# A change to a kernel

A Trainium2 kernel in raw Bass. Each change is traced through the code before it is run; then its result is given, and at the end why.

## The inputs

From the reference program:

~~~python
kernel_name = 'mk_gnn_resnorm_d1_gnn_r8_773186'
_drawn_inputs = setup_inputs
def setup_inputs(seed: int=0):
    np.random.seed(seed)
    _w = jnp.asarray
    def _rec_inputs():
        import jax
        import jax.numpy as jnp
        _gk = jax.random.key(seed)
        x = -0.000202 + 1 * jax.random.normal(jax.random.fold_in(_gk, 1), (6250, 128), jnp.float32)
        _s = jax.random.randint(jax.random.fold_in(_gk, 2), (50000,), 0, 6250, jnp.int32)
        _d = jax.random.randint(jax.random.fold_in(_gk, 3), (50000,), 0, 6250, jnp.int32)
        _loop = jnp.arange(6250, dtype=jnp.int32)
        src = jnp.concatenate([_s, _d, _loop])
        dst = jnp.concatenate([_d, _s, _loop])
        _o = jnp.argsort(dst, stable=True)
        src = src[_o]
        dst = dst[_o]
        edge_type_8 = jax.random.randint(jax.random.fold_in(_gk, 12), (106250,), 0, 8, jnp.int32)
        return (x, src, dst, edge_type_8)
    x, src, dst, edge_type_8 = _rec_inputs()
    def _L0_gnn_setup():
        import jax, jax.numpy as jnp
        import numpy as np
        N = 6250
        E = 200000
        D = 128
        R = 8
        L = 3
        def _rgcn_layer(x, src, dst, edge_type, W, W_root, b):
            n = x.shape[0]
            out = x @ W_root + b
            x_src = x[src]
            for r in range(R):
                mask = (edge_type == r).astype(x.dtype)
                agg = jax.ops.segment_sum(x_src * mask[:, None], dst, num_segments=n)
                cnt = jax.ops.segment_sum(mask, dst, num_segments=n)
                mean = agg / jnp.maximum(cnt, 1.0)[:, None]
                out = out + mean @ W[r]
            return out
        key = jax.random.key(seed)
        ks = jax.random.split(key, 6)
        x = jax.random.normal(ks[0], (N, D), dtype=jnp.float32)
        edge_index = jax.random.randint(ks[1], (2, E), 0, N)
        edge_type = jax.random.randint(ks[2], (E,), 0, R)
        scale = 1.0 / np.sqrt(D)
        Ws = jax.random.normal(ks[3], (L, R, D, D), dtype=jnp.float32) * scale
        W_roots = jax.random.normal(ks[4], (L, D, D), dtype=jnp.float32) * scale
        bs = jnp.zeros((L, D), dtype=jnp.float32)
        return {'x': x, 'edge_index': edge_index, 'edge_type': edge_type, 'Ws': Ws, 'W_roots': W_roots, 'bs': bs}
    _L0_gnn_all = _L0_gnn_setup()
    _L0_gnn_in = {k: v for k, v in _L0_gnn_all.items() if k in ('Ws', 'W_roots', 'bs')}
    del _L0_gnn_all
    return {'x': x, 'src': src, 'dst': dst, 'edge_type_8': edge_type_8, 'L0_gnn_Ws': _L0_gnn_in['Ws'], 'L0_gnn_W_roots': _L0_gnn_in['W_roots'], 'L0_gnn_bs': _L0_gnn_in['bs']}
def setup_inputs(seed=0):
    import zlib
    import numpy as np
    out = dict(_drawn_inputs(seed))
    spreads = {'L0_gnn_bs': (0.0, 0.1)}
    factors = {}
    for name, (base, spread) in spreads.items():
        noise = np.random.default_rng([zlib.crc32(name.encode()), seed]).standard_normal(out[name].shape)
        drawn = base * np.exp(spread * noise) if base else spread * noise
        out[name] = jnp.asarray(drawn.astype(out[name].dtype))
    for name, factor in factors.items():
        out[name] = (out[name] * factor).astype(out[name].dtype)
    return out
~~~

## The kernel

This version passes the check below. Parts that the changes do not touch are left out, as marked.

~~~python
from contextlib import ExitStack
import concourse.bass as bass
from concourse import mybir
F32 = mybir.dt.float32
BF16 = mybir.dt.bfloat16
I32 = mybir.dt.int32
ALU = mybir.AluOpType
ACT = mybir.ActivationFunctionType
AX = mybir.AxisListType
N = 6250
E = 106250
D = 128
R = 8
L = 3
P = 128
EPS = 1e-5
RAW = -(-E // (P * P))
FULL = E // (P * P)
TAIL = (E - FULL * P * P) // P
REST = E - FULL * P * P - TAIL * P
CH = 32
GT = 4
G = CH // GT
PAIR = 2 * GT
NI = -(-E // (P * CH))
assert NI % 2 == 0
NT = NI * CH
WIN = 16
KEYS = R * WIN
BUCKETS = -(-N // WIN)
BWIN = 32
CT = 8
PARTS = 3
NO_TYPE = 2000
BLK = 512
NB = -(-N // BLK)
NS = -(-N // P)
TB = BLK // P
NTAIL = N - (NS - 1) * P
NPAD = N + WIN
BPAD = BUCKETS + BWIN
def rgcn(nc, x, src, dst, typ, Ws, Wr, bs, out, table):
    with ExitStack() as ctx:
        def sb(name, shape, dt):
            return ctx.enter_context(nc.sbuf_tensor(name, shape, dt))
        def sem(name):
            return ctx.enter_context(nc.semaphore(name))
        def pair(name):
            return [sem(f"{name}{i}") for i in range(2)]
        ident = sb("ident", [P, P], F32)
        ident_bf = sb("ident_bf", [P, P], BF16)
        zeros = sb("zeros", [P, P], BF16)
        iota_1 = sb("iota_1", [P, P], F32)
        iota_bf = sb("iota_bf", [P, P, CT], BF16)
# ... lines 55 to 58 left out
        low_bkt = sb("low_bkt", [P, RAW], F32)
        src_t = sb("src_t", [P, RAW * P], I32)
        rel_t = sb("rel_t", [P, RAW * P], F32)
        typ_t = sb("typ_t", [P, RAW * P], F32)
        cell_t = sb("cell_t", [P, RAW * P], BF16)
        brel_t = sb("brel_t", [P, RAW * P], F32)
        rel_k = sb("rel_k", [P, NT], F32)
        brel_k = sb("brel_k", [P, NT + CH], F32)
        crel_k = rel_k
        crel_bf = sb("crel_bf", [P, NT], BF16)
        key = sb("key", [P, NT], F32)
        weight = sb("weight", [P, NT + CH], F32)
        base_f = sb("base_f", [1, RAW * P], F32)
        span_f = sb("span_f", [1, RAW * P], F32)
        bucket_f = brel_k[0:1, 0:NT]
        over_f = key[0:1, :]
        reach_f = weight[0:1, 0:NT]
        first_f = sb("first_f", [1, NI], F32)
        count_k = sb("count_k", [1, NI + 1], I32)
        base_0 = sb("base_0", [1, NT + CH], I32)
        base_k = sb("base_k", [1, NT + CH], I32)
        bucket_0 = sb("bucket_0", [1, NT + CH], I32)
        bucket_k = sb("bucket_k", [1, NT + CH], I32)
        span_i = sb("span_i", [1, 5], I32)
        passes = sb("passes", [1, 2], I32)
        idx = sb("idx", [P, 2, G, GT], I32)
        ring = sb("ring", [P, 2, G, GT, D], F32)
        onehot = sb("onehot", [P, 2, GT, KEYS], F32)
        oh_cell = sb("oh_cell", [P, 2, P, GT], BF16)
        count_cell = sb("count_cell", [P, 2, P, CT], BF16)
        count_bkt = sb("count_bkt", [P, 2, BWIN, CH], BF16)
        oh_cell_t = sb("oh_cell_t", [P, 2, GT * P], BF16)
        oh_bkt = sb("oh_bkt", [P, CH, 2], BF16)
        picked = sb("picked", [P, CH, 2, PARTS], F32)
        sums = sb("sums", [D, 2, R, PAIR, WIN], F32)
        inverse = sb("inverse", [P, BPAD], F32)
        inv_rest = sb("inv_rest", [P, BPAD], F32)
        inv_parts = sb("inv_parts", [P, BPAD, PARTS], BF16)
        with ExitStack() as early:
            def sb_early(name, shape, dt):
                return early.enter_context(nc.sbuf_tensor(name, shape, dt))
# ... lines 100 to 109 left out
        x_rows = out_t[:, :].rearrange("p (t d) -> p t d", d=D)
# ... lines 111 to 119 left out
        ps_a = [ctx.enter_context(nc.psum_tensor(f"ps_a{i}", [P, BLK], F32)) for i in range(2)]
        ps_o = [ctx.enter_context(nc.psum_tensor(f"ps_o{i}", [P, BLK], F32)) for i in range(2)]
        ps_r = [ctx.enter_context(nc.psum_tensor(f"ps_r{i}", [P, BLK], F32)) for i in range(2)]
        ps_c = ps_a
        ps_w = ctx.enter_context(nc.psum_tensor("ps_w", [P, BLK], F32))
        dst_in = sem("dst_in")
        typ_in = sem("typ_in")
        src_in = sem("src_in")
        x_in = sem("x_in")
        w_in = sem("w_in")
        table_in = sem("table_in")
# ... lines 131 to 148 left out
        windows_free = sem("windows_free")
        cell_full = pair("cell_full")
        cell_free = pair("cell_free")
        turned_full = pair("turned_full")
        turned_free = pair("turned_free")
        windows_full = sem("windows_full")
        weights_full = sem("weights_full")
        weights_free = sem("weights_free")
        h_ready = sem("h_ready")
        w_ready = sem("w_ready")
        w_used = sem("w_used")
        root_added = sem("root_added")
        sums_ready = [sem(f"sums_ready_{e}") for e in ("pe", "act")]
        rows_full = pair("rows_full")
        table_ready = sem("table_ready")
        idx_full = [[sem(f"idx_full{h}_{q}") for q in range(G)] for h in range(2)]
        gathered = [[sem(f"gathered{h}_{q}") for q in range(G)] for h in range(2)]
# ... lines 166 to 185 left out
        def take(eng, credit):
            eng.wait_ge(credit, 1)
            eng.sem_inc(credit, -1)
        def load_value(eng, ap, lo, hi, why):
            _, v = nc.values_load_multi_w_load_instructions(
                ap, engines=[eng.engine], min_val=lo, max_val=hi, skip_runtime_bounds_check_because=why)
            return v
        def load_passes(eng):
            return load_value(eng, passes[0:1, 0:1], 1, BUCKETS + 1, "a span of nodes over the window")[0]
        def load_bases(eng, start, n):
            return load_value(eng, base_k[0:1, bass.ds(start, n)], 0, N, "the chip clamps them to N")
        def load_buckets(eng, start, n):
            return load_value(eng, bucket_k[0:1, bass.ds(start, n)], 0, BUCKETS,
                              "the chip clamps them to the number of buckets")
        def block_cols(n):
            return min(BLK, N - n * BLK)
        def tile_rows(n):
            return min(P, N - n * P)
        def blocks_of(n):
            return range(n * TB, min((n + 1) * TB, NS))
        block = ctx.enter_context(nc.Block())
        @block.sync
        def _(sp):
            cut = FULL * P * P
            sp.wait_ge(raw_cleared, 3)
            for raw, flat, landed in ((raw_dst, dst, dst_in), (raw_typ, typ, typ_in), (raw_src, src, src_in)):
                sp.dma_start(raw[:, 0:FULL, :], flat[0:cut].rearrange("(b p e) -> p b e", p=P, e=P))\
# ... lines 213 to 218 left out
                if raw is raw_dst:
                    sp.dma_start(raw[TAIL:TAIL + 1, FULL, REST:P],
                                 flat[E - (P - REST):E].rearrange("(p e) -> p e", p=1)).then_inc(landed, 16)
                    for tile in range(TAIL + 1, NT - FULL * P):
                        sp.dma_start(raw[tile:tile + 1, FULL, :],
                                     flat[E - P:E].rearrange("(p e) -> p e", p=1)).then_inc(landed, 16)
            def load_weights(layer, landed):
                sp.dma_start(w_rel[:, :, :], Ws[bass.ds(layer, 1), :, :, :].rearrange("l r k d -> k (l r) d"))\
                  .then_inc(w_in, 16)
                sp.dma_start(w_root[:, :], Wr[bass.ds(layer, 1), :, :].rearrange("l k d -> (l k) d"))\
                  .then_inc(w_in, 16)
                sp.dma_start(bias[:, :], bs[bass.ds(layer, 1), :].rearrange("l d -> d l"))\
                  .then_inc(w_in, 16)
                sp.wait_ge(w_in, landed)
                sp.sem_inc(w_ready, 1)
            load_weights(0, 48)
            with sp.Fori(1, L) as layer:
                take(sp, w_used)
                load_weights(layer, layer * 48 + 48)
                for n in range(NB):
                    take(sp, rows_full[n % 2])
                    lo, cols = n * BLK, block_cols(n)
                    if cols == BLK:
                        sp.dma_start(table[lo:lo + BLK, :].rearrange("(t p) d -> p t d", p=P),
                                     rows[:, n * TB:(n + 1) * TB, :]).then_inc(table_in, 16)
                    else:
                        sp.dma_start(table[lo:N, :], rows[0:cols, n * TB, :]).then_inc(table_in, 16)
                sp.wait_ge(table_in, layer * (16 * NB))
                sp.sem_inc(table_ready, 1)
            take(sp, h_free)
            whole = (NS - 1) * P
            sp.dma_start(x_again[:, 0:NS - 1, :], x[0:whole, :].rearrange("(t p) d -> p t d", p=P))\
              .then_inc(x_in, 16)
            sp.dma_start(x_again[0:NTAIL, NS - 1, :], x[whole:N, :]).then_inc(x_in, 16)
            for n in range(NB):
                take(sp, out_full)
                lo, cols = n * BLK, block_cols(n)
                if cols == BLK:
                    sp.dma_start(out[lo:lo + BLK, :].rearrange("(t p) d -> p t d", p=P),
                                 rows[:, n * TB:(n + 1) * TB, :]).then_inc(out_in, 16)
                else:
                    sp.dma_start(out[lo:N, :], rows[0:cols, n * TB, :]).then_inc(out_in, 16)
            sp.wait_ge(out_in, 16 * NB)
        @block.gpsimd
        def _(pool):
# ... lines 264 to 272 left out
            def gather_pass(source):
                with pool.Fori(0, NI // 2):
                    for h in range(2):
                        for q in range(G):
                            take(pool, idx_full[h][q])
                            for t in range(GT):
                                nc.gpsimd.indirect_dma_start(
                                    out=ring[:, h, q, t, :], out_offset=None, in_=source,
                                    in_offset=bass.IndirectOffsetOnAxis(ap=idx[:, h, q, t:t + 1], axis=0))\
                                  .then_inc(gathered[h][q], 16)
            take(pool, passes_ready[2])
            count_of = load_passes(pool)
# ... lines 285 to 291 left out
        def _(dve):
            def done(ins):
                ins.then_inc(dve_step, 1)
                dve.wait_ge(dve_step, 1)
                dve.sem_inc(dve_step, -1)
            dve.wait_ge(dst_in, 16 * (4 + NT - FULL * P - TAIL - 1))
            nc.vector.tensor_scalar(bkt_i[:, :, :], raw_dst[:, :, :], WIN.bit_length() - 1, None,
                                    ALU.arith_shift_right)
# ... lines 300 to 327 left out
            for row in (base_f, span_f):
                for b in range(2):
                    lo, hi = b * BLK, min((b + 1) * BLK, RAW * P)
                    take(dve, r_full_dve[b])
                    done(nc.vector.tensor_copy(row[0:1, lo:hi], ps_r[b][0:1, 0:hi - lo]))
                    dve.sem_inc(r_free[b], 1)
            done(nc.vector.tensor_copy(base_0[:, :], base_f[:, 0:NT + CH]))
            nc.vector.tensor_scalar(bucket_0[:, :], base_0[:, :], WIN.bit_length() - 1, None,
                                    ALU.arith_shift_right)
            done(nc.vector.tensor_reduce(span_i[0:1, 0:1], span_f[0:1, :], AX.X, ALU.max))
            done(nc.vector.tensor_scalar(span_i[0:1, 1:2], span_i[0:1, 0:1], WIN.bit_length() - 1, None,
                                         ALU.arith_shift_right))
# ... lines 340 to 357 left out
            counts_of = load_value(dve, passes[0:1, 1:2], 1, BUCKETS, "buckets over a window's")[0]
            def cells(start, q):
                b = q % 2
                take(dve, cell_free[b])
                nc.vector.tensor_tensor(
                    oh_cell[:, b, :, :],
                    cell_t[:, bass.ds(start + q * GT, GT)].unsqueeze(1).broadcast_to([P, P, GT]),
                    iota_bf[:, :, 0:GT], ALU.is_equal).then_inc(cell_full[b], 1)
            def count_cells(unit, g):
                take(dve, count_cell_free[g % 2])
                nc.vector.tensor_tensor(
                    count_cell[:, g % 2, :, :],
                    cell_t[:, bass.ds(unit * CH + g * CT, CT)].unsqueeze(1).broadcast_to([P, P, CT]),
                    iota_bf[:, :, :], ALU.is_equal).then_inc(count_cell_full[g % 2], 1)
            def add_counts(entry, h):
                start = load_value(dve, count_k[0:1, bass.ds(entry, 1)], 0, BUCKETS,
                                   "the chip clamps them to the number of buckets")[0]
                here = inverse[:, bass.ds(start, BWIN)]
                done(nc.vector.tensor_tensor(here, here, ps_c[h][:, 0:BWIN], ALU.add))
                dve.sem_inc(count_free[h], 1)
# ... lines 378 to 410 left out
            take(dve, index_ready)
            done(nc.vector.tensor_copy(src_t[:, NT:NT + 2 * CH], src_t[:, 0:2 * CH]))
            def first_windows():
                nc.vector.tensor_copy(base_k[:, :], base_0[:, :])
                nc.vector.tensor_copy(bucket_k[:, :], bucket_0[:, :])
                nc.vector.tensor_copy(brel_k[:, :], brel_t[:, 0:NT + CH])
                done(nc.vector.tensor_copy(rel_k[:, :], rel_t[:, 0:NT]))
            def next_windows():
                nc.vector.tensor_scalar(base_k[:, :], base_k[:, :], float(WIN), float(N), ALU.add, ALU.min)
                nc.vector.tensor_scalar(bucket_k[:, :], bucket_k[:, :], 1.0, float(BUCKETS), ALU.add, ALU.min)
                nc.vector.tensor_scalar(brel_k[:, :], brel_k[:, :], 1.0, None, ALU.subtract)
                done(nc.vector.tensor_scalar(rel_k[:, :], rel_k[:, :], float(WIN), None, ALU.subtract))
            def weights(start):
                take(dve, weights_full)
                dve.sem_inc(turned_free[(G - 1) % 2], 1)
                done(nc.vector.tensor_tensor(
                    oh_bkt[:, :, 0:2], brel_k[:, bass.ds(start, CH)].unsqueeze(2).broadcast_to([P, CH, 2]),
                    iota_bf[:, 0:2, 0].unsqueeze(1).broadcast_to([P, CH, 2]), ALU.is_equal))
                done(nc.vector.tensor_tensor(
                    picked[:, :, :, :], ps_w[:, 0:CH * 2 * PARTS].rearrange("p (c w k) -> p c w k", w=2, k=PARTS),
                    oh_bkt[:, :, 0:2].unsqueeze(3).broadcast_to([P, CH, 2, PARTS]), ALU.mult))
                dve.sem_inc(weights_free, 1)
                done(nc.vector.tensor_reduce(weight[:, bass.ds(start, CH)],
                                             picked[:, :, :, :].rearrange("p c w k -> p c (w k)"), AX.X, ALU.add))
            def keys():
                done(nc.vector.tensor_tensor(key[:, :], typ_t[:, 0:NT], rel_k[:, :], ALU.add))
                done(nc.vector.scalar_tensor_tensor(key[:, :], rel_k[:, :], 0.0, key[:, :], ALU.is_ge, ALU.mult))
                done(nc.vector.scalar_tensor_tensor(key[:, :], rel_k[:, :], float(WIN), key[:, :],
                                                    ALU.is_lt, ALU.mult))
            def weigh(it, q, t):
                b, col = q % 2, it * CH + (q * GT + t)
                ins = nc.vector.tensor_scalar(
                    onehot[:, b, t, :], iota_1[:, :], key[:, bass.ds(col, 1)],
                    weight[:, bass.ds(col, 1)], ALU.is_equal, ALU.mult)
                if t + 1 == GT:
                    ins.then_inc(oh_full[b], 1)
            def refill(it, h, q):
                take(dve, oh_free[q % 2])
                nc.vector.tensor_copy(idx[:, h, q, :], src_t[:, bass.ds((it + 2) * CH + q * GT, GT)])\
                  .then_inc(idx_full[h][q], 1)
            def add_out(start, q, t):
                b, at = q // 2 % 2, (q % 2 * GT + t) * WIN
                here = out_t[:, bass.ds(start[t], WIN)]
                take(dve, added)
                nc.vector.tensor_tensor(here, here, ps_o[b][:, at:at + WIN], ALU.add).then_inc(added, 1)
            def slot(it, h, q):
                if q < G:
                    refill(it, h, q)
                    cells((it + 1) * CH, q)
                if q >= 2:
                    start = load_bases(dve, it * CH + (q - 2) * GT, GT)
                    if q % 2 == 0:
                        take(dve, o_full[(q - 2) // 2 % 2])
                        dve.sem_inc(sums_free[(q - 2) // 2 % 2], 1)
                for t in range(GT):
                    if q + 2 < G:
                        weigh(it, q + 2, t)
                    if q >= 2:
                        add_out(start, q - 2, t)
                if q >= 2 and q % 2 == 1:
                    dve.wait_ge(added, 1)
                    dve.sem_inc(o_free[(q - 2) // 2 % 2], 1)
            def layer_sums():
                first_windows()
                with dve.Fori(0, count_of):
                    dve.sem_inc(windows_full, 1)
                    keys()
                    for q in range(G):
                        cells(0, q)
                    weights(0)
                    take(dve, root_added)
                    with dve.Fori(0, NI // 2) as two:
                        for h in range(2):
                            it = two * 2 + h
                            for q in range(2):
                                for t in range(GT):
                                    weigh(it, q, t)
                            for q in range(G + 2):
                                slot(it, h, q)
                            weights((it + 1) * CH)
                    take(dve, windows_free)
                    next_windows()
                dve.wait_ge(added, 1)
# ... lines 494 to 507 left out
            def add_residual(n):
                b, part, tiles = n % 2, tile_rows(n * TB), len(blocks_of(n))
                take(dve, r_full_dve[b])
                nc.vector.tensor_tensor(
                    rows[0:part, n * TB:n * TB + tiles, :], x_again[0:part, n * TB:n * TB + tiles, :],
                    ps_r[b][0:part, 0:tiles * D].rearrange("p (t d) -> p t d", d=D), ALU.add)\
                    .then_inc(residual_in, 1)
            def take_stats(n):
                dve.wait_ge(residual_in, n + 1)
                dve.sem_inc(r_free[n % 2], 1)
                for s in blocks_of(n):
                    part = tile_rows(s)
                    ins = nc.vector.bn_stats(stats[0:part, s, :], rows[0:part, s, :])
                ins.then_inc(stats_in, 1)
            def take_moments(n):
                dve.wait_ge(stats_in, n + 1)
                for s in blocks_of(n):
                    part = tile_rows(s)
                    ins = nc.vector.bn_aggr(moments[0:part, s, :], stats[0:part, s, :])
                ins.then_inc(var_ready, 1)
            def invert(n):
                dve.wait_ge(std_ready, n + 1)
                part, lo, hi = tile_rows(n * TB), n * TB, n * TB + len(blocks_of(n))
                nc.vector.reciprocal(rstd[0:part, lo:hi], std[0:part, lo:hi]).then_inc(rstd_ready, 1)
                dve.wait_ge(rstd_ready, n + 1)
                nc.vector.scalar_tensor_tensor(shift[0:part, lo:hi], moments[0:part, lo:hi, 0], -1.0,
                                               rstd[0:part, lo:hi], ALU.mult, ALU.mult)\
                    .then_inc(shift_ready, 1)
            dve.wait_ge(x_in, 64)
            for n in range(NB + 3):
                if n < NB:
# ... lines 539 to 546 left out
        def _(act):
            def done(ins):
                ins.then_inc(act_step, 1)
                act.wait_ge(act_step, 1)
                act.sem_inc(act_step, -1)
            whole = (NS - 1) * P
            act.dma_start(x_rows[:, 0:NS - 1, :], x[0:whole, :].rearrange("(t p) d -> p t d", p=P))\
               .then_inc(x_in, 16)
            act.dma_start(x_rows[0:NTAIL, NS - 1, :], x[whole:N, :]).then_inc(x_in, 16)
            for b in range(2):
                act.sem_inc(a_free[b], 1)
            def to_columns(to):
                for b in range(2):
                    lo, hi = b * BLK, min((b + 1) * BLK, RAW * P)
                    take(act, r_full_act[b])
                    done(nc.scalar.copy(to[:, lo:hi], ps_r[b][:, 0:hi - lo]))
                    act.sem_inc(r_free[b], 1)
# ... lines 564 to 567 left out
            for h in range(2):
                for q in range(G):
                    at = h * CH + q * GT
                    nc.scalar.copy(idx[:, h, q, :], src_t[:, at:at + GT]).then_inc(idx_full[h][q], 1)
            to_columns(rel_t)
            to_columns(typ_t)
# ... lines 574 to 582 left out
            done(nc.scalar.activation(out_t[:, N:NPAD], ident[:, 0:WIN], ACT.Copy, scale=0.0))
            def turned(q):
                b = q % 2
                take(act, r_full_act[b])
                act.sem_inc(cell_free[b], 1)
                take(act, turned_free[b])
                done(nc.scalar.copy(oh_cell_t[:, b, :], ps_r[b][:, :]))
                act.sem_inc(r_free[b], 1)
                act.sem_inc(turned_full[b], 1)
            def evacuate(q):
                a, b, at = q % 2, q // 2 % 2, q % 2 * GT
                take(act, a_full[a])
                act.sem_inc(oh_free[a], 1)
                if q % 2 == 0:
                    take(act, sums_free[b])
                done(nc.scalar.copy(sums[:, b, :, at:at + GT, :].rearrange("p r t w -> p t r w"),
                                    ps_a[a][:, :].rearrange("p (t r w) -> p t r w", r=R, t=GT)))
                act.sem_inc(a_free[a], 1)
                if q % 2 == 1:
                    act.sem_inc(sums_full[b], 1)
            def root_and_sums(last=False):
                for n in range(NB):
                    b, cols = n % 2, block_cols(n)
                    take(act, r_full_act[b])
                    done(nc.scalar.activation(out_t[:, n * BLK:n * BLK + cols], ps_r[b][:, 0:cols],
                                              ACT.Identity, bias=bias[:, 0:1]))
                    act.sem_inc(r_free[b], 1)
                if last:
                    act.sem_inc(h_free, 1)
                with act.Fori(0, count_of):
                    act.sem_inc(root_added, 1)
                    for q in range(G):
                        turned(q)
                    with act.Fori(0, NI):
                        evacuate(0)
                        for q in range(G):
                            if q + 1 < G:
                                evacuate(q + 1)
                            if q >= 1:
                                turned(q - 1)
                        turned(G - 1)
            with act.Fori(0, L - 1):
                root_and_sums()
                take(act, sums_ready[1])
# ... lines 627 to 651 left out
        def _(pe):
            for b in range(2):
                pe.sem_inc(r_free[b], 1)
                pe.sem_inc(sums_free[b], 1)
                pe.sem_inc(o_free[b], 1)
                pe.sem_inc(turned_free[b], 1)
                pe.sem_inc(cell_free[b], 1)
                pe.sem_inc(count_free[b], 1)
            pe.sem_inc(count_cell_free[0], 1)
            pe.sem_inc(weights_free, 1)
            pe.wait_ge(const_ready, 3)
            take(pe, low_ready)
            for cols in (low, high):
# ... lines 665 to 670 left out
            def to_columns(raw):
                for b in range(2):
                    take(pe, r_free[b])
                    for n in range(b * TB, min((b + 1) * TB, RAW)):
                        ins = nc.tensor.transpose(ps_r[b][:, (n - b * TB) * P:(n - b * TB + 1) * P],
                                                  raw[:, n, :], ident[:, :])
                    ins.then_inc(r_full_act[b], 1)
# ... lines 678 to 686 left out
            for b in range(2):
                lo, hi = b * BLK, min((b + 1) * BLK, NT)
                take(pe, r_free[b])
                nc.tensor.matmul(ps_r[b][:, 0:hi - lo], ones[:, :], over_f[:, lo:hi], start=True, stop=True)\
                    .then_inc(r_full_dve[b], 1)
            pe.wait_ge(x_in, 32)
            for n in range(NB):
                b = n % 2
# ... lines 695 to 703 left out
            with pe.Fori(0, counts_of):
# ... lines 705 to 707 left out
                with pe.Fori(0, NI // 2):
                    for h in range(2):
                        take(pe, bkt_full[h])
                        take(pe, count_free[h])
                        for g in range(CH // CT):
# ... lines 713 to 718 left out
                            ins.then_inc(count_cell_free[g % 2], 1)
            def turn(q):
                b = q % 2
                take(pe, cell_full[b])
                take(pe, r_free[b])
                for t in range(GT):
                    ins = nc.tensor.matmul(ps_r[b][:, t * P:(t + 1) * P], oh_cell[:, b, :, t], ident_bf[:, :],
                                           start=True, stop=True)
                ins.then_inc(r_full_act[b], 1)
            def look_up(start, q):
                b = q % 2
                bucket = load_buckets(pe, start + q * GT, GT)
                if q == 0:
                    take(pe, weights_free)
                take(pe, turned_full[b])
                for t in range(GT):
                    at = (q * GT + t) * 2 * PARTS
                    ins = nc.tensor.matmul(ps_w[:, at:at + 2 * PARTS], oh_cell_t[:, b, t * P:(t + 1) * P],
                                           inv_parts[:, bass.ds(bucket[t], 2), :].rearrange("p w k -> p (w k)"),
                                           start=True, stop=True)
                ins.then_inc(turned_free[b] if q + 1 < G else weights_full, 1)
            done_of = pe.alloc_register("gathers_done")
            pe.reg_mov(done_of, 0)
            def sum_edges(h, q, target):
                b = q % 2
                take(pe, oh_full[b])
                take(pe, a_free[b])
                pe.wait_ge(gathered[h][q], target)
                for t in range(GT):
                    ins = nc.tensor.matmul(ps_a[b][:, t * KEYS:(t + 1) * KEYS], ring[:, h, q, t, :],
                                           onehot[:, b, t, :], start=True, stop=True)
                ins.then_inc(a_full[b], 1)
            def apply_types(u):
                b = u % 2
                take(pe, sums_full[b])
                take(pe, o_free[b])
                for r in range(R):
                    ins = nc.tensor.matmul(ps_o[b][:, 0:PAIR * WIN], w_rel[:, r, :],
                                           sums[:, b, r, :, :].rearrange("p t w -> p (t w)"),
                                           start=(r == 0), stop=(r == R - 1))
                ins.then_inc(o_full[b], 1)
            def root_and_sums():
                take(pe, w_ready)
                take(pe, h_ready)
                for n in range(NB):
                    b, cols = n % 2, block_cols(n)
                    take(pe, r_free[b])
                    nc.tensor.matmul(ps_r[b][:, 0:cols], w_root[:, :], h_t[:, n * BLK:n * BLK + cols],
                                     start=True, stop=True).then_inc(r_full_act[b], 1)
                with pe.Fori(0, count_of):
                    take(pe, windows_full)
                    for q in range(G):
                        turn(q)
                        if q > 0:
                            look_up(0, q - 1)
                    look_up(0, G - 1)
                    with pe.Fori(0, NI // 2) as two:
                        pe.reg_add(done_of, done_of, GT * 16)
                        target = pe.snap(done_of)
                        for h in range(2):
                            after = (two * 2 + (h + 1)) * CH
                            sum_edges(h, 0, target)
                            for q in range(G):
                                if q + 1 < G:
                                    sum_edges(h, q + 1, target)
                                if q % 2 == 1:
                                    apply_types(q // 2)
                                if q >= 1:
                                    turn(q - 1)
                                if q >= 2:
                                    look_up(after, q - 2)
                            turn(G - 1)
                            look_up(after, G - 2)
                            look_up(after, G - 1)
                    pe.sem_inc(windows_free, 1)
            with pe.Fori(0, L - 1):
                root_and_sums()
                take(pe, sums_ready[0])
# ... lines 797 to 815 left out
_INS = ["x", "src", "dst", "edge_type_8", "L0_gnn_Ws", "L0_gnn_W_roots", "L0_gnn_bs"]
def kernel(**inputs):
# ... lines 818 to 823 left out
    for name in _INS:
        a = _np.ascontiguousarray(inputs[name])
        arrays[f"in_{name}"] = a
        args.append(nc.dram_tensor(f"in_{name}", a.shape, _mybir.dt.from_np(a.dtype), kind="ExternalInput").ap())
    out = nc.dram_tensor("out_rows", (N, D), F32, kind="ExternalOutput").ap()
    table = nc.dram_tensor("node_table", (N, D), F32, kind="Internal").ap()
# ... lines 830 to 833 left out
~~~

## The check

Each version is built for the chip and then run in the instruction-level simulator with its race detector on. The run must end, and the outputs must be finite and agree with the reference within bounds. A version can fail by a data race, a semaphore race, a deadlock, NaN or inf, wrong values, a read of memory that it has not written, or a refusal by the build. The simulator fills memory that was never written with NaN and refuses most reads of bytes that still belong to an earlier tile. The race detector takes semaphore waits and drains, with what follows from them, as order. Queue order serves between TensorE's matmuls and transposes, except in the row-tile case below; on another engine it does not order a compute instruction's write after an earlier compute instruction's read, whatever the distance. It also counts as data races, when nothing orders them, two engines on one PSUM bank and 32-partition quadrant, reads included; two matmuls from different row tiles of one tiling mode into one bank and quadrant; and two Pool instructions in which different Q7 cores both read or both write the same 16 partitions, the cores being counted from each operand's start partition. A wait on an engine's compute instruction covers its earlier compute instructions. Most reads of SBUF or PSUM bytes last written under another tensor's name are refused, padding included.

## Change 1, to the kernel above

~~~diff
--- before.py
+++ after.py
@@ -21,6 +21,8 @@
 CH = 32
 GT = 4
 G = CH // GT
+LOOK = 4
+AHEAD = 3 * LOOK
 PAIR = 2 * GT
 NI = -(-E // (P * CH))
 assert NI % 2 == 0
@@ -63,11 +65,11 @@
         cell_t = sb("cell_t", [P, RAW * P], BF16)
         brel_t = sb("brel_t", [P, RAW * P], F32)
         rel_k = sb("rel_k", [P, NT], F32)
-        brel_k = sb("brel_k", [P, NT + CH], F32)
+        brel_k = sb("brel_k", [P, NT + AHEAD * GT], F32)
         crel_k = rel_k
         crel_bf = sb("crel_bf", [P, NT], BF16)
         key = sb("key", [P, NT], F32)
-        weight = sb("weight", [P, NT + CH], F32)
+        weight = sb("weight", [P, NT + AHEAD * GT], F32)
         base_f = sb("base_f", [1, RAW * P], F32)
         span_f = sb("span_f", [1, RAW * P], F32)
         bucket_f = brel_k[0:1, 0:NT]
@@ -75,10 +77,10 @@
         reach_f = weight[0:1, 0:NT]
         first_f = sb("first_f", [1, NI], F32)
         count_k = sb("count_k", [1, NI + 1], I32)
-        base_0 = sb("base_0", [1, NT + CH], I32)
-        base_k = sb("base_k", [1, NT + CH], I32)
-        bucket_0 = sb("bucket_0", [1, NT + CH], I32)
-        bucket_k = sb("bucket_k", [1, NT + CH], I32)
+        base_0 = sb("base_0", [1, NT + AHEAD * GT], I32)
+        base_k = sb("base_k", [1, NT + AHEAD * GT], I32)
+        bucket_0 = sb("bucket_0", [1, NT + AHEAD * GT], I32)
+        bucket_k = sb("bucket_k", [1, NT + AHEAD * GT], I32)
         span_i = sb("span_i", [1, 5], I32)
         passes = sb("passes", [1, 2], I32)
         idx = sb("idx", [P, 2, G, GT], I32)
@@ -88,8 +90,8 @@
         count_cell = sb("count_cell", [P, 2, P, CT], BF16)
         count_bkt = sb("count_bkt", [P, 2, BWIN, CH], BF16)
         oh_cell_t = sb("oh_cell_t", [P, 2, GT * P], BF16)
-        oh_bkt = sb("oh_bkt", [P, CH, 2], BF16)
-        picked = sb("picked", [P, CH, 2, PARTS], F32)
+        oh_bkt = sb("oh_bkt", [P, LOOK * GT, 2], BF16)
+        picked = sb("picked", [P, LOOK * GT, 2, PARTS], F32)
         sums = sb("sums", [D, 2, R, PAIR, WIN], F32)
         inverse = sb("inverse", [P, BPAD], F32)
         inv_rest = sb("inv_rest", [P, BPAD], F32)
@@ -152,8 +154,9 @@
         turned_full = pair("turned_full")
         turned_free = pair("turned_free")
         windows_full = sem("windows_full")
-        weights_full = sem("weights_full")
-        weights_free = sem("weights_free")
+        weights_full = pair("weights_full")
+        weights_free = pair("weights_free")
+        weights_step = sem("weights_step")
         h_ready = sem("h_ready")
         w_ready = sem("w_ready")
         w_used = sem("w_used")
@@ -222,6 +225,10 @@
                     for tile in range(TAIL + 1, NT - FULL * P):
                         sp.dma_start(raw[tile:tile + 1, FULL, :],
                                      flat[E - P:E].rearrange("(p e) -> p e", p=1)).then_inc(landed, 16)
+            whole = (NS - 1) * P
+            sp.dma_start(x_rows[:, 0:NS - 1, :], x[0:whole, :].rearrange("(t p) d -> p t d", p=P))\
+              .then_inc(x_in, 16)
+            sp.dma_start(x_rows[0:NTAIL, NS - 1, :], x[whole:N, :]).then_inc(x_in, 16)
             def load_weights(layer, landed):
                 sp.dma_start(w_rel[:, :, :], Ws[bass.ds(layer, 1), :, :, :].rearrange("l r k d -> k (l r) d"))\
                   .then_inc(w_in, 16)
@@ -246,7 +253,6 @@
                 sp.wait_ge(table_in, layer * (16 * NB))
                 sp.sem_inc(table_ready, 1)
             take(sp, h_free)
-            whole = (NS - 1) * P
             sp.dma_start(x_again[:, 0:NS - 1, :], x[0:whole, :].rearrange("(t p) d -> p t d", p=P))\
               .then_inc(x_in, 16)
             sp.dma_start(x_again[0:NTAIL, NS - 1, :], x[whole:N, :]).then_inc(x_in, 16)
@@ -331,7 +337,7 @@
                     take(dve, r_full_dve[b])
                     done(nc.vector.tensor_copy(row[0:1, lo:hi], ps_r[b][0:1, 0:hi - lo]))
                     dve.sem_inc(r_free[b], 1)
-            done(nc.vector.tensor_copy(base_0[:, :], base_f[:, 0:NT + CH]))
+            done(nc.vector.tensor_copy(base_0[:, :], base_f[:, 0:NT + AHEAD * GT]))
             nc.vector.tensor_scalar(bucket_0[:, :], base_0[:, :], WIN.bit_length() - 1, None,
                                     ALU.arith_shift_right)
             done(nc.vector.tensor_reduce(span_i[0:1, 0:1], span_f[0:1, :], AX.X, ALU.max))
@@ -413,60 +419,80 @@
             def first_windows():
                 nc.vector.tensor_copy(base_k[:, :], base_0[:, :])
                 nc.vector.tensor_copy(bucket_k[:, :], bucket_0[:, :])
-                nc.vector.tensor_copy(brel_k[:, :], brel_t[:, 0:NT + CH])
+                nc.vector.tensor_copy(brel_k[:, :], brel_t[:, 0:NT + AHEAD * GT])
                 done(nc.vector.tensor_copy(rel_k[:, :], rel_t[:, 0:NT]))
             def next_windows():
                 nc.vector.tensor_scalar(base_k[:, :], base_k[:, :], float(WIN), float(N), ALU.add, ALU.min)
                 nc.vector.tensor_scalar(bucket_k[:, :], bucket_k[:, :], 1.0, float(BUCKETS), ALU.add, ALU.min)
                 nc.vector.tensor_scalar(brel_k[:, :], brel_k[:, :], 1.0, None, ALU.subtract)
                 done(nc.vector.tensor_scalar(rel_k[:, :], rel_k[:, :], float(WIN), None, ALU.subtract))
-            def weights(start):
-                take(dve, weights_full)
-                dve.sem_inc(turned_free[(G - 1) % 2], 1)
-                done(nc.vector.tensor_tensor(
-                    oh_bkt[:, :, 0:2], brel_k[:, bass.ds(start, CH)].unsqueeze(2).broadcast_to([P, CH, 2]),
-                    iota_bf[:, 0:2, 0].unsqueeze(1).broadcast_to([P, CH, 2]), ALU.is_equal))
-                done(nc.vector.tensor_tensor(
-                    picked[:, :, :, :], ps_w[:, 0:CH * 2 * PARTS].rearrange("p (c w k) -> p c w k", w=2, k=PARTS),
-                    oh_bkt[:, :, 0:2].unsqueeze(3).broadcast_to([P, CH, 2, PARTS]), ALU.mult))
-                dve.sem_inc(weights_free, 1)
-                done(nc.vector.tensor_reduce(weight[:, bass.ds(start, CH)],
-                                             picked[:, :, :, :].rearrange("p c w k -> p c (w k)"), AX.X, ALU.add))
+            def which_bucket(start):
+                nc.vector.tensor_tensor(
+                    oh_bkt[:, :, :],
+                    brel_k[:, bass.ds(start, LOOK * GT)].unsqueeze(2).broadcast_to([P, LOOK * GT, 2]),
+                    iota_bf[:, 0:2, 0].unsqueeze(1).broadcast_to([P, LOOK * GT, 2]), ALU.is_equal)\
+                    .then_inc(weights_step, 1)
+            def pick(r):
+                take(dve, weights_full[r])
+                take(dve, weights_step)
+                at = r * LOOK * GT * 2 * PARTS
+                nc.vector.tensor_tensor(
+                    picked[:, :, :, :],
+                    ps_w[:, at:at + LOOK * GT * 2 * PARTS].rearrange("p (c w k) -> p c w k", w=2, k=PARTS),
+                    oh_bkt[:, :, :].unsqueeze(3).broadcast_to([P, LOOK * GT, 2, PARTS]), ALU.mult)\
+                    .then_inc(weights_step, 1)
+            def add_parts(start, r):
+                take(dve, weights_step)
+                dve.sem_inc(weights_free[r], 1)
+                nc.vector.tensor_reduce(weight[:, bass.ds(start, LOOK * GT)],
+                                        picked[:, :, :, :].rearrange("p c w k -> p c (w k)"), AX.X, ALU.add)\
+                    .then_inc(weights_step, 1)
             def keys():
                 done(nc.vector.tensor_tensor(key[:, :], typ_t[:, 0:NT], rel_k[:, :], ALU.add))
                 done(nc.vector.scalar_tensor_tensor(key[:, :], rel_k[:, :], 0.0, key[:, :], ALU.is_ge, ALU.mult))
                 done(nc.vector.scalar_tensor_tensor(key[:, :], rel_k[:, :], float(WIN), key[:, :],
                                                     ALU.is_lt, ALU.mult))
-            def weigh(it, q, t):
-                b, col = q % 2, it * CH + (q * GT + t)
+            def weigh(first, q, t):
+                b, col = q % 2, first + (q * GT + t)
                 ins = nc.vector.tensor_scalar(
                     onehot[:, b, t, :], iota_1[:, :], key[:, bass.ds(col, 1)],
                     weight[:, bass.ds(col, 1)], ALU.is_equal, ALU.mult)
                 if t + 1 == GT:
                     ins.then_inc(oh_full[b], 1)
-            def refill(it, h, q):
+            def refill(first, q):
                 take(dve, oh_free[q % 2])
-                nc.vector.tensor_copy(idx[:, h, q, :], src_t[:, bass.ds((it + 2) * CH + q * GT, GT)])\
-                  .then_inc(idx_full[h][q], 1)
+                nc.vector.tensor_copy(idx[:, q // G, q % G, :],
+                                      src_t[:, bass.ds(first + (2 * CH + q * GT), GT)])\
+                  .then_inc(idx_full[q // G][q % G], 1)
             def add_out(start, q, t):
                 b, at = q // 2 % 2, (q % 2 * GT + t) * WIN
                 here = out_t[:, bass.ds(start[t], WIN)]
                 take(dve, added)
                 nc.vector.tensor_tensor(here, here, ps_o[b][:, at:at + WIN], ALU.add).then_inc(added, 1)
-            def slot(it, h, q):
-                if q < G:
-                    refill(it, h, q)
-                    cells((it + 1) * CH, q)
+            def slot(first, q):
+                looks = q % LOOK == 0 and q < 2 * G
+                at, r = first + (q + AHEAD - 2 * LOOK) * GT, q // LOOK % 2
+                if q < 2 * G:
+                    refill(first, q)
+                    cells(first + AHEAD * GT, q)
+                if looks:
+                    which_bucket(at)
                 if q >= 2:
-                    start = load_bases(dve, it * CH + (q - 2) * GT, GT)
+                    start = load_bases(dve, first + (q - 2) * GT, GT)
                     if q % 2 == 0:
                         take(dve, o_full[(q - 2) // 2 % 2])
                         dve.sem_inc(sums_free[(q - 2) // 2 % 2], 1)
                 for t in range(GT):
-                    if q + 2 < G:
-                        weigh(it, q + 2, t)
+                    if q + 2 < 2 * G:
+                        weigh(first, q + 2, t)
                     if q >= 2:
                         add_out(start, q - 2, t)
+                    if looks and t == 0:
+                        pick(r)
+                    if looks and t == 2:
+                        add_parts(at, r)
+                if looks:
+                    take(dve, weights_step)
                 if q >= 2 and q % 2 == 1:
                     dve.wait_ge(added, 1)
                     dve.sem_inc(o_free[(q - 2) // 2 % 2], 1)
@@ -475,19 +501,24 @@
                 with dve.Fori(0, count_of):
                     dve.sem_inc(windows_full, 1)
                     keys()
-                    for q in range(G):
+                    for q in range(AHEAD):
                         cells(0, q)
-                    weights(0)
+                        if q == LOOK:
+                            which_bucket(0)
+                            pick(1)
+                            add_parts(0, 1)
+                            take(dve, weights_step)
                     take(dve, root_added)
                     with dve.Fori(0, NI // 2) as two:
-                        for h in range(2):
-                            it = two * 2 + h
-                            for q in range(2):
-                                for t in range(GT):
-                                    weigh(it, q, t)
-                            for q in range(G + 2):
-                                slot(it, h, q)
-                            weights((it + 1) * CH)
+                        first = two * (2 * CH)
+                        for q in range(2):
+                            for t in range(GT):
+                                weigh(first, q, t)
+                        for q in range(2 * G + 2):
+                            slot(first, q)
+                    for r in range(2):
+                        take(dve, weights_full[r])
+                        dve.sem_inc(weights_free[r], 1)
                     take(dve, windows_free)
                     next_windows()
                 dve.wait_ge(added, 1)
@@ -549,10 +580,6 @@
                 ins.then_inc(act_step, 1)
                 act.wait_ge(act_step, 1)
                 act.sem_inc(act_step, -1)
-            whole = (NS - 1) * P
-            act.dma_start(x_rows[:, 0:NS - 1, :], x[0:whole, :].rearrange("(t p) d -> p t d", p=P))\
-               .then_inc(x_in, 16)
-            act.dma_start(x_rows[0:NTAIL, NS - 1, :], x[whole:N, :]).then_inc(x_in, 16)
             for b in range(2):
                 act.sem_inc(a_free[b], 1)
             def to_columns(to):
@@ -611,16 +638,16 @@
                     act.sem_inc(h_free, 1)
                 with act.Fori(0, count_of):
                     act.sem_inc(root_added, 1)
-                    for q in range(G):
+                    for q in range(AHEAD):
                         turned(q)
-                    with act.Fori(0, NI):
+                    with act.Fori(0, NI // 2):
                         evacuate(0)
-                        for q in range(G):
-                            if q + 1 < G:
+                        for q in range(2 * G):
+                            if q + 1 < 2 * G:
                                 evacuate(q + 1)
                             if q >= 1:
                                 turned(q - 1)
-                        turned(G - 1)
+                        turned(2 * G - 1)
             with act.Fori(0, L - 1):
                 root_and_sums()
                 take(act, sums_ready[1])
@@ -657,8 +684,8 @@
                 pe.sem_inc(turned_free[b], 1)
                 pe.sem_inc(cell_free[b], 1)
                 pe.sem_inc(count_free[b], 1)
+                pe.sem_inc(weights_free[b], 1)
             pe.sem_inc(count_cell_free[0], 1)
-            pe.sem_inc(weights_free, 1)
             pe.wait_ge(const_ready, 3)
             take(pe, low_ready)
             for cols in (low, high):
@@ -725,27 +752,30 @@
                     ins = nc.tensor.matmul(ps_r[b][:, t * P:(t + 1) * P], oh_cell[:, b, :, t], ident_bf[:, :],
                                            start=True, stop=True)
                 ins.then_inc(r_full_act[b], 1)
-            def look_up(start, q):
-                b = q % 2
+            def look_up(start, q, odd):
+                b, r = q % 2, (q // LOOK + odd) % 2
                 bucket = load_buckets(pe, start + q * GT, GT)
-                if q == 0:
-                    take(pe, weights_free)
+                if q % LOOK == 0:
+                    take(pe, weights_free[r])
                 take(pe, turned_full[b])
                 for t in range(GT):
-                    at = (q * GT + t) * 2 * PARTS
+                    at = ((r * LOOK + q % LOOK) * GT + t) * 2 * PARTS
                     ins = nc.tensor.matmul(ps_w[:, at:at + 2 * PARTS], oh_cell_t[:, b, t * P:(t + 1) * P],
                                            inv_parts[:, bass.ds(bucket[t], 2), :].rearrange("p w k -> p (w k)"),
                                            start=True, stop=True)
-                ins.then_inc(turned_free[b] if q + 1 < G else weights_full, 1)
+                ins.then_inc(turned_free[b], 1)
+                if q % LOOK == LOOK - 1:
+                    nc.tensor.matmul(ps_w[:, BLK - 1:BLK], zeros[:, :], zeros[:, 0:1], start=True, stop=True)\
+                        .then_inc(weights_full[r], 1)
             done_of = pe.alloc_register("gathers_done")
             pe.reg_mov(done_of, 0)
-            def sum_edges(h, q, target):
+            def sum_edges(q, target):
                 b = q % 2
                 take(pe, oh_full[b])
                 take(pe, a_free[b])
-                pe.wait_ge(gathered[h][q], target)
+                pe.wait_ge(gathered[q // G][q % G], target)
                 for t in range(GT):
-                    ins = nc.tensor.matmul(ps_a[b][:, t * KEYS:(t + 1) * KEYS], ring[:, h, q, t, :],
+                    ins = nc.tensor.matmul(ps_a[b][:, t * KEYS:(t + 1) * KEYS], ring[:, q // G, q % G, t, :],
                                            onehot[:, b, t, :], start=True, stop=True)
                 ins.then_inc(a_full[b], 1)
             def apply_types(u):
@@ -767,29 +797,28 @@
                                      start=True, stop=True).then_inc(r_full_act[b], 1)
                 with pe.Fori(0, count_of):
                     take(pe, windows_full)
-                    for q in range(G):
+                    for q in range(AHEAD):
                         turn(q)
                         if q > 0:
-                            look_up(0, q - 1)
-                    look_up(0, G - 1)
+                            look_up(0, q - 1, 1)
+                    look_up(0, AHEAD - 1, 1)
                     with pe.Fori(0, NI // 2) as two:
                         pe.reg_add(done_of, done_of, GT * 16)
                         target = pe.snap(done_of)
-                        for h in range(2):
-                            after = (two * 2 + (h + 1)) * CH
-                            sum_edges(h, 0, target)
-                            for q in range(G):
-                                if q + 1 < G:
-                                    sum_edges(h, q + 1, target)
-                                if q % 2 == 1:
-                                    apply_types(q // 2)
-                                if q >= 1:
-                                    turn(q - 1)
-                                if q >= 2:
-                                    look_up(after, q - 2)
-                            turn(G - 1)
-                            look_up(after, G - 2)
-                            look_up(after, G - 1)
+                        after = two * (2 * CH) + AHEAD * GT
+                        sum_edges(0, target)
+                        for q in range(2 * G):
+                            if q + 1 < 2 * G:
+                                sum_edges(q + 1, target)
+                            if q % 2 == 1:
+                                apply_types(q // 2)
+                            if q >= 1:
+                                turn(q - 1)
+                            if q >= 2:
+                                look_up(after, q - 2, 0)
+                        turn(2 * G - 1)
+                        look_up(after, 2 * G - 2, 0)
+                        look_up(after, 2 * G - 1, 0)
                     pe.sem_inc(windows_free, 1)
             with pe.Fori(0, L - 1):
                 root_and_sums()
~~~

### Trace

1. The hunks, in order.
   - New `LOOK = 4`, `AHEAD = 12`.
   - `brel_k`, `weight`, `base_0`, `base_k`, `bucket_0` and `bucket_k` grow from NT+32 to NT+48 columns.
   - `oh_bkt` and `picked` shrink from 32 to 16 columns.
   - `weights_full` and `weights_free` become pairs; `weights_step` is new.
   - The `x_rows` load moves from the Activation queue to the SP queue.
   - The copies of `base_f` and `brel_t` widen.
   - `weights` splits into `which_bucket`, `pick` and `add_parts`; `weigh`, `refill` and `slot` take `first`, with q over 0..15.
   - The DVE prologue makes 12 cells, and a drain of both `weights_full` follows the loop.
   - Activation runs 12 `turned`, then NI // 2 trips of 16.
   - PE: `weights_free` credits for both, `look_up` on two regions of `ps_w`, a dummy matmul to column 511, and one flat loop of 16.

2. Constants. RAW = 7, so the raw rows hold 896 columns. NI = 26, NT = 832, G = 8. NT + AHEAD * GT = 880, within the 896 of `base_f` and `brel_t`.

3. Indices on the last trip, `first` = 12 * 64 = 768. `cells`: 768 + 48 + 60 = 876, ending at 880 of 896. `refill`: 768 + 64 + 60 = 892, ending at 896, which the copy `src_t[:, NT:NT + 2 * CH]` fills. `which_bucket` at q = 12: 768 + 64 = 832, ending at 848. `look_up`: 768 + 48 + 60 = 876, ending at 880 of `bucket_k`. All are inside. Columns 864 to 879 come from the same wide rows; the clearing of the raw block is left out, so its value there is not judged.

4. Moved load. Is `x_rows` now late or unordered? `x_rows` is a view of `out_t` made before the blocks. The two DMAs still add 32 to `x_in`, PE still does `pe.wait_ge(x_in, 32)`, and the later x_again pair still brings 64. `whole` is defined before its later use in the same function. SP waits only `raw_cleared` before them. Closed.

5. Region parity. Call a unit four columns and a group four units. PE's prologue uses `(q // LOOK + odd) % 2` with odd = 1: group 0 goes to region 1, group 1 to 0, group 2 to 1. The loop starts at group 3 with odd = 0: region 0, then 1, 0, 1. DVE's prologue picks group 0 from region 1. `slot(first, 0)` has at = first + 16, group 1, r = 0; q = 4 picks group 2 with r = 1; q = 8 group 3, r = 0; q = 12 group 4, r = 1. A trip moves four groups, so parity holds. Values would be read from the right region.

6. Counts. Groups looked up per window: 3 + 13 * 4 = 55. Picks: 1 + 52 = 53. The drain takes one of each `weights_full` and gives back both `weights_free`, leaving 1 and 1 as at the start. `weights_step` goes up by `which_bucket`, is taken by `pick`, up by pick, taken by `add_parts`, up, taken at the slot's end: back to 0. Those takes also order `oh_bkt`, `picked` and `weight` through the Vector pipeline.

7. Deadlock? In the prologue, `look_up` of unit 8 needs `weights_free[1]`, taken by group 0 and returned by `add_parts(0, 1)` after cells 4. In the loop, `look_up(after, 0)` needs `weights_free[0]`, returned in slot 0; slot 0's refill needs `oh_free[0]`, given after `sum_edges(0)`, which PE reaches after all prologue look-ups. Unit 16's look-up needs region 1, returned in slot 4, whose `o_full[1]` comes from `apply_types(1)` before it in PE order. No cycle is seen.

8. Dummy matmul. `zeros` is an existing BF16 constant. Column 511 lies outside both regions (0..95 and 96..191). Its start flag clears bits, not data, and each other matmul into `ps_w` stands alone with start=True. It does, however, write the same bank.

9. Bank sharing. `ps_w` is [P, BLK] F32, 2 KiB per partition: one bank with both regions. Previously PE filled all 192 columns, then DVE read, then `weights_free` let PE in again. Can PE now write one region while `pick` reads the other? By the Trainium skill's PSUM page, two engines on one bank and quadrant collide even at disjoint columns.

10. Prologue. `pick(1)` waits for `look_up` of unit 3. The next write is `look_up` of unit 4, after PE's `turn(5)`, which takes `cell_full[1]` from `cells(0, 5)`; that is issued after `take(dve, weights_step)` at q = 4. So this pick is ordered before unit 4. Closed there.

11. Slot 0. Refill waits `oh_free[0]`, after `sum_edges(0)`, behind every earlier look-up in PE order. The next one, `look_up(after, 0)`, takes `weights_free[0]`, given only after this slot's pick. Ordered on both sides, on any trip.

12. Slot 4 picks group 2 from region 1. Lower side: refill waits on `sum_edges(4)`. `cells` takes `cell_free[0]`, from `turned(2)`, hence PE's `turn(2)` done. Pick also comes after `take(dve, o_full[1])`, from `apply_types(1)`. `weights_full[1]` was posted for group 2 at the end of PE's prologue, so it orders nothing recent. PE's order around there is: q = 2, `look_up(0)`; q = 3, `sum_edges(4)`, `apply_types(1)`, `turn(2)`, `look_up(1)`; q = 4, `sum_edges(5)`, `turn(3)`, `look_up(2)`. Thus everything to `turn(2)` precedes pick, but `look_up(1)` and `look_up(2)` do not.

13. Upper side: does anything hold those two until pick ends? `look_up(1)` takes `weights_free` only at `q % LOOK == 0`, so not here. It takes `turned_full[1]`, from Activation's copy of unit 13, whose cells were made in slot 1. `sum_edges(5)` needs `oh_full[1]` from `weigh(first, 5, 3)`, in slot 3. `turn(3)` needs slot 3's cells. `look_up(2)` needs `turned_full[0]` of slot 2's cells. All precede slot 4's pick on DVE. The first PE wait that pick stands before is `sum_edges(6)`, through `weigh(first, 6, 3)` later in slot 4.

14. So `look_up(1)` and `look_up(2)` write columns 0..95 of `ps_w` on all quadrants with no order against pick's Vector read of columns 96..191 of that bank. Slot 8 repeats this with `look_up(5)` and `look_up(6)` in region 1 against a read of region 0; slot 12 with 9 and 10.

15. Weighing. Shapes, parity, counts and waits close. The unordered pair of step 14 is present in the first trip of the first window whatever the timing, and the check counts it as a data race. Nothing found would stop the run earlier. The forecast is a PSUM bank conflict on `ps_w` in slot 4.

Verdict before the run: it fails with a data race (chance of passing: 6 in 100).

### Result

The version failed with a data race.

~~~text
PsumBankConflict: PSUM bank conflict (core 0): DVE READ(ps_w) and the earlier PE WRITE(ps_w) both use PSUM bank 6, partitions 0-31, and nothing orders them: the earlier instruction is PE instruction #1113 and engine DVE is only synchronized with PE instructions through #1097.
Prior Instruction I-7090 :  PE Matmult out=[dt.float32@ps_w_set+66:[[512, 128], [1, 6]]] in=[dt.bfloat16@inv_parts_set:R[PE_tmp_7088][[1269, 128], [1, 6]], dt.bfloat16@oh_cell_t_set+384:[[1024, 128], [1, 128]]] start_tensor_calc=True stop_tensor_calc=True tile_size=(128, 128) tile_position=(0, 0)  update:S[turned_free0]++1
Current Instruction I-1510 : DVE TensorTensor out=[dt.float32@picked_set:[[96, 128], [1, 96]]] in=[dt.float32@ps_w_set+96:[[512, 128], [1, 96]], dt.bfloat16@oh_bkt_set:[[32, 128], [1, 32], [0, 3]]] op=AluOpType.mult  update:S[weights_step]++1
~~~

## Trying a fix

Step 14 already found this fault. The message's earlier PE Matmult at `ps_w_set+66` is `look_up(after, 2, 0)`; the DVE read at `ps_w_set+96` is `pick(1)`. Both use bank 6, ordered only through PE #1097, not #1113. Each region needs its own bank.

~~~diff
--- before.py
+++ after.py
@@ -125,4 +125,5 @@
         ps_c = ps_a
         ps_w = ctx.enter_context(nc.psum_tensor("ps_w", [P, BLK], F32))
+        ps_looks = [ps_w, ctx.enter_context(nc.psum_tensor("ps_w1", [P, BLK], F32))]
         dst_in = sem("dst_in")
         typ_in = sem("typ_in")
@@ -439,5 +440,5 @@
                 nc.vector.tensor_tensor(
                     picked[:, :, :, :],
-                    ps_w[:, at:at + LOOK * GT * 2 * PARTS].rearrange("p (c w k) -> p c w k", w=2, k=PARTS),
+                    ps_looks[r][:, at:at + LOOK * GT * 2 * PARTS].rearrange("p (c w k) -> p c w k", w=2, k=PARTS),
                     oh_bkt[:, :, :].unsqueeze(3).broadcast_to([P, LOOK * GT, 2, PARTS]), ALU.mult)\
                     .then_inc(weights_step, 1)
@@ -761,10 +762,10 @@
                 for t in range(GT):
                     at = ((r * LOOK + q % LOOK) * GT + t) * 2 * PARTS
-                    ins = nc.tensor.matmul(ps_w[:, at:at + 2 * PARTS], oh_cell_t[:, b, t * P:(t + 1) * P],
+                    ins = nc.tensor.matmul(ps_looks[r][:, at:at + 2 * PARTS], oh_cell_t[:, b, t * P:(t + 1) * P],
                                            inv_parts[:, bass.ds(bucket[t], 2), :].rearrange("p w k -> p (w k)"),
                                            start=True, stop=True)
                 ins.then_inc(turned_free[b], 1)
                 if q % LOOK == LOOK - 1:
-                    nc.tensor.matmul(ps_w[:, BLK - 1:BLK], zeros[:, :], zeros[:, 0:1], start=True, stop=True)\
+                    nc.tensor.matmul(ps_looks[r][:, BLK - 1:BLK], zeros[:, :], zeros[:, 0:1], start=True, stop=True)\
                         .then_inc(weights_full[r], 1)
             done_of = pe.alloc_register("gathers_done")
~~~

With `ps_looks[r]`, every look-up and dummy matmul of a group writes only that group's bank. `weights_full[r]` puts them before `pick`, and `weights_free[r]` holds back the next group. The printed PSUM tensors rise from seven banks to eight, exactly the space available. A left-out allocation would overflow it, though bank 6 for `ps_w` makes that unlikely. The other risks are unseen uses of columns 864 to 879 and a second hidden race; counts and parity stay unchanged. Chance of passing: 86 in 100.

The patched version passed the check.

The run confirms that nothing else in the change fails the check; the patched version was not run on a chip. The patch cures the fault: no region's writes share a bank with the other region's `pick`, and the look-ahead stays. It spends the eighth PSUM bank. "Each region needs its own bank" is too strong: a semaphore order between the two regions would also do. No left-out allocation overflowed PSUM.

## Why change 1 failed

By the rule on the Trainium skill's PSUM page, two engines that access one bank and quadrant at the same time conflict, disjoint columns included; the check also counts such a pair when nothing orders it. Before the change, `weights_full` and `weights_free` gated the whole of `ps_w`; afterwards each pair guards one region only. The page reports status 1004 and wrong data when such accesses overlap, so a chip run can be harmed (not run).

The trace in hindsight. The forecast before the first run was right. Steps 12 to 14 decided it: `turn(2)` is the last PE work ordered before slot 4's `pick`. After it come `look_up(1)`, `sum_edges(5)`, `turn(3)` and `look_up(2)`, 16 matmuls, which is the message's gap.

Two steps contain false words. Step 1 says "`slot` take `first`, with q over 0..15"; `slot` runs over `range(2 * G + 2)`, 0 to 17. Step 14 says `look_up(1)` and `look_up(2)` "write columns 0..95"; they write 24 to 47 and 48 to 71.

The patched version settles the doubts over deadlock, indices and parity for the simulator. Step 3 left the values of columns 864 to 879 to unprinted clearing lines; the run passed with them.

To carry over. When one PSUM tensor is split into regions with separate full and free semaphores, check whether the regions share a bank and quadrant. If they do, either waits must order one engine's accesses to one region against another engine's accesses to the other, as with the PE writes and Vector reads here, or the regions must be placed in different banks or quadrants.
